# A change to a kernel

A Trainium2 kernel in Tile for eight cores. Each change is traced through the code before it is run; then its result is given, and at the end why.

## The inputs

The reference program's inputs, by name, type and shape, before any split over the cores:

~~~text
L0_attn_hidden_states: bfloat16 [2, 512, 512]
L0_attn_in_proj_w: bfloat16 [18560, 512]
L0_attn_conv_w: bfloat16 [10240, 1, 4]
L0_attn_conv_b: bfloat16 [10240]
L0_attn_dt_bias: bfloat16 [128]
L0_attn_A_log: bfloat16 [128]
L0_attn_D: bfloat16 [128]
L0_attn_norm_weight: bfloat16 [8192]
L0_attn_out_proj_w: bfloat16 [512, 8192]
L0_ffn_W_base: bfloat16 [512, 512]
L0_ffn_b_base: bfloat16 [512]
L0_ffn_W_router: bfloat16 [8, 512]
L0_ffn_A: bfloat16 [8, 16, 512]
L0_ffn_B: bfloat16 [8, 512, 16]
~~~

## The kernel

This version passes the check below. Parts that the changes do not touch are left out, as marked.

~~~python
from concourse import mybir
import concourse.bass as bass
F32 = mybir.dt.float32
BF = mybir.dt.bfloat16
ALU = mybir.AluOpType
ACT = mybir.ActivationFunctionType
AX = mybir.AxisListType
CORES = ("core_a", "core_b", "hbm")
GROUPS = [list(range(8))]
NB, L, D = 2, 512, 512
NT = 8
EPS = 1e-5
PE_PAIRS = (0,)
NA = 6
def input_shard_spec():
    return {
        "L0_attn_out_proj_w": (None, CORES),
        "L0_attn_dt_bias": (CORES,),
        "L0_attn_A_log": (CORES,),
        "L0_attn_D": (CORES,),
        "L0_attn_norm_weight": (CORES,),
    }
def kernel(tc, ins, outs):
    nc = tc.nc
    out = outs[0]
    x_d = ins["L0_attn_hidden_states"]
    w_d = ins["L0_attn_in_proj_w"]
    cw_d = ins["L0_attn_conv_w"]
    cb_d = ins["L0_attn_conv_b"]
    wo_d = ins["L0_attn_out_proj_w"]
    pid = nc.partition_id()
    import contextlib
    with contextlib.ExitStack() as st:
        cst = st.enter_context(tc.tile_pool(name="cst", bufs=1))
        w1 = st.enter_context(tc.tile_pool(name="w1", bufs=1))
        w2 = st.enter_context(tc.tile_pool(name="w2", bufs=2))
        psA = st.enter_context(tc.tile_pool(name="psA", bufs=2, space=bass.MemoryType.PSUM))
        psB = st.enter_context(tc.tile_pool(name="psB", bufs=2, space=bass.MemoryType.PSUM))
        def A_(shape=(128, 1024), dt=F32):
            return psA.tile(list(shape), dt, name="pA", tag="pA")
        psn = [0]
        def B_(shape=(128, 512), dt=F32, tag=None):
            if tag is None:
                tag = ("pB", "pT", "pB", "pO")[psn[0] % 4]
                psn[0] += 1
            return psB.tile(list(shape), dt, name=tag, tag=tag, bufs=2 if tag == "pB" else 1)
        def G_(shape=(128, 512), dt=F32):
            return B_(shape, dt, "pB")
        def T_(shape=(128, 512), dt=F32):
            return B_(shape, dt, "pT")
        def O_(shape=(128, 512), dt=F32):
            return B_(shape, dt, "pO")
        early = contextlib.ExitStack()
        stg = early.enter_context(tc.tile_pool(name="stg", bufs=3))
        ea = early.enter_context(tc.tile_pool(name="ea", bufs=1))
        ewk = early.enter_context(tc.tile_pool(name="ewk", bufs=2))
        x2d = x_d.rearrange("b l d -> (b l) d")
        xown = ea.tile([128, D], BF, name="xown")
        nc.sync.dma_start(out=xown[:], in_=x2d[bass.ds(pid * 128, 128), :])
        def wraw(src, n=4, pool=stg, tag="wraw"):
            t_ = pool.tile([128, n, 4 * D // n], BF, name="wraw", tag=tag)
            nc.sync.dma_start(out=t_[:], in_=src)
            return t_
        wbc = ea.tile([128, 2, D], BF, name="wbc")
        wdt = ea.tile([16, D], BF, name="wdt")
        nc.sync.dma_start(out=wbc[:, 0, :], in_=w_d[bass.ds(16384 + pid * 128, 128), :])
        nc.sync.dma_start(out=wbc[:, 1, :], in_=w_d[bass.ds(17408 + pid * 128, 128), :])
        cw = cst.tile([128, 10, 4], BF, name="cw")
        cbbc = cst.tile([128, 2], BF, name="cbbc")
        cbh = cst.tile([128, 8], BF, name="cbh")
        Dt = cst.tile([128, 8], BF, name="Dt")
        small = cst.tile([128, 3, 16], BF, name="small")
        cw2 = cw_d.rearrange("c o k -> c (o k)")
        nc.sync.dma_start(out=cw[:, 0, :], in_=cw2[bass.ds(8192 + pid * 128, 128), :])
        nc.sync.dma_start(out=cw[:, 1, :], in_=cw2[bass.ds(9216 + pid * 128, 128), :])
        nc.sync.dma_start(out=wdt[:], in_=w_d[bass.ds(18432 + pid * 16, 16), :])
        nc.sync.dma_start(out=cbbc[:, 0:1], in_=cb_d[bass.ds(8192 + pid * 128, 128)].unsqueeze(1))
        nc.sync.dma_start(out=cbbc[:, 1:2], in_=cb_d[bass.ds(9216 + pid * 128, 128)].unsqueeze(1))
        nc.sync.dma_start(out=small[:, 0, :], in_=ins["L0_attn_dt_bias"][:].unsqueeze(0).to_broadcast([128, 16]))
        nc.sync.dma_start(out=small[:, 1, :], in_=ins["L0_attn_A_log"][:].unsqueeze(0).to_broadcast([128, 16]))
        nc.sync.dma_start(out=cw[:, 2:10, :], in_=cw2[bass.ds(pid * 1024, 1024), :].rearrange("(t p) k -> p t k", p=128))
        wh = [wraw(w_d[bass.ds(8192 + pid * 1024, 512), :].rearrange("(t p) d -> p t d", p=128))]
        identf = ea.tile([128, 128], F32, name="identf")
        ident = cst.tile([128, 128], BF, name="ident")
        tri = ea.tile([128, 128], F32, name="tri")
        stri = ea.tile([128, 128], F32, name="stri")
        onesf = ea.tile([128, 128], F32, name="onesf")
        maskb = cst.tile([128, 128], BF, name="maskb")
        ones1 = cst.tile([1, 128], BF, name="ones1")
        onec = cst.tile([128, 1], BF, name="onec")
        mhalf = cst.tile([128, 8], F32, name="mhalf")
# ... lines 92 to 94 left out
        nc.gpsimd.affine_select(out=identf[:], in_=onesf[:], pattern=[[-1, 128]], compare_op=ALU.is_equal, fill=0.0, base=0, channel_multiplier=1)
        nc.gpsimd.affine_select(out=tri[:], in_=onesf[:], pattern=[[1, 128]], compare_op=ALU.is_ge, fill=0.0, base=0, channel_multiplier=-1)
        nc.gpsimd.affine_select(out=stri[:], in_=onesf[:], pattern=[[-1, 128]], compare_op=ALU.is_gt, fill=0.0, base=0, channel_multiplier=1)
        nc.vector.tensor_copy(out=maskb[:], in_=tri[:])
        nc.vector.memset(ones1[:], 1.0)
        nc.vector.memset(onec[:], 1.0)
        dg0 = ea.tile([128, 6, 4, 128], BF, name="dg0")
        DI = {0: 0, 1: 1}
        for p_ in PE_PAIRS:
            for j in range(2):
                DI[2 + 2 * p_ + j] = len(DI)
        dg = cst.tile([128, len(DI), 4, 128], BF, name="dg")
        def dgt(t):
            return dg[:, DI[t]] if t in DI else dg0[:, t - 4]
        def diag(t):
            for k in range(4):
                nc.vector.tensor_scalar(out=dgt(t)[:, k, :], in0=ident[:], scalar1=cw[:, t, k:k + 1], scalar2=None, op0=ALU.mult)
        xnA = cst.tile([128, 8, 512], BF, name="xnA")
        xnv = xnA[:].rearrange("p (b c) (k l) -> p b c k l", b=2, k=4)
        def xr(c, k):
            return xnv[:, :, c, k, :]
        def lnorm():
            s6 = ea.tile([128, 6], F32, name="s6")
            mv = ea.tile([128, 2], F32, name="mv")
            ve = ea.tile([128, 1], F32, name="ve")
            rs = ea.tile([128, 1], F32, name="rs")
            xn = ea.tile([128, D], BF, name="xn")
            xo = ea.tile([128, 512], BF, name="xo")
            nc.vector.bn_stats(out=s6[:], in_=xown[:])
            nc.vector.bn_aggr(out=mv[:], in_=s6[:])
            nc.vector.tensor_scalar(out=ve[:], in0=mv[:, 1:2], scalar1=EPS, scalar2=None, op0=ALU.add)
            nc.gpsimd.tensor_tensor(out=rs[:], in0=ve[:], in1=mhalf[:, 0:1], op=ALU.pow)
            nc.vector.tensor_scalar(out=xn[:], in0=xown[:], scalar1=mv[:, 0:1], scalar2=rs[:], op0=ALU.subtract, op1=ALU.mult)
            pt = B_((128, 512), BF)
            for k in range(4):
                last = nc.tensor.transpose(pt[:, k * 128:(k + 1) * 128], xn[:, k * 128:(k + 1) * 128], ident[:])
            xoi = nc.vector.tensor_copy(out=xo[:], in_=pt[:])
            with tc.collective(replica_groups=GROUPS, shared_outs=[xnA[:]], sems=1, stream="xn") as cc:
                inc = cc.remote_dma_broadcast_einops(xnA[:], xo[:], remote_sem=cc.sems[0], repeat="R p f -> S p R f")
                cc.wait_inc(cc.sems[0], inc, acquire=[xnA[:]])
            return last.ins, xoi.ins
        def wtrans(dst, src, n, pairs=2, ps=None, eng=None):
            for t0 in range(0, n, pairs):
                m = min(pairs, n - t0)
                pt = (ps or B_)((128, 4, m * 128), BF)
                for j in range(m):
                    for k in range(4):
                        nc.tensor.transpose(pt[:, k, j * 128:(j + 1) * 128], src[:, t0 + j, k * 128:(k + 1) * 128], ident[:])
                cp = (nc.scalar.copy if eng is nc.scalar else eng.tensor_copy if eng else nc.any.tensor_copy)(out=dst[:, :, t0 * 128:(t0 + m) * 128], in_=pt[:])
            return cp.ins
        wbcT = cst.tile([128, 4, 256], BF, name="wbcT")
        wdtT = ea.tile([128, 4, 16], BF, name="wdtT")
        whT = cst.tile([128, 4, 1024], BF, name="whT")
        wgT = cst.tile([128, 4, 1024], BF, name="wgT")
        woT = cst.tile([128, 8, 512], BF, name="woT")
        gat = [cst.tile([128, 8, 2, 256 if c in (0, 3) else 384], BF, name=f"gat{c}") for c in range(4)]
        pay = [None] * 4
        CO = 128
        BO = [128, 256, 256]
        hpbc = cst.tile([128, 2, 2, 132], BF, name="hpbc")
        nc.gpsimd.memset(hpbc[:, :, :, 0:4], 0.0)
        def bc_in(c):
            pay[c] = w2.tile([128, 2, 256 if c in (0, 3) else 384], BF, name="pay", tag="pay")
            pb = G_((128, 2, 2, 128))
            for t in range(2):
                for k in range(4):
                    nc.tensor.matmul(pb[:, t], lhsT=wbcT[:, k, t * 128:(t + 1) * 128], rhs=xr(c, k), start=(k == 0), stop=(k == 3))
            hp = hpbc
            if c > 0:
                nc.gpsimd.tensor_copy(out=hp[:, :, :, 0:4], in_=hp[:, :, :, 128:132])
            nc.vector.tensor_copy(out=hp[:, :, :, 4:132], in_=pb[:])
        bct = {}
        def bc_conv(c):
            hp = hpbc
            pcv = G_((128, 2, 2, 128))
            for t in range(2):
                for k in range(4):
                    nc.tensor.matmul(pcv[:, t], lhsT=dg[:, t, k, :], rhs=hp[:, t, :, k + 1:k + 129], start=(k == 0), stop=(k == 3))
            bT = w1.tile([128, 2, 128], BF, name="bT", tag="bT")
            cT = w1.tile([128, 2, 128], BF, name="cT", tag="cT")
            nc.scalar.activation(bT[:], pcv[:, 0], ACT.Silu, bias=cbbc[:, 0:1])
            nc.scalar.activation(cT[:], pcv[:, 1], ACT.Silu, bias=cbbc[:, 1:2])
            bct[c] = bT, cT
        def bc_out(c):
            bT, cT = bct[c]
            pg = G_((128, 2, 128))
            for b in range(2):
                nc.tensor.matmul(pg[:, b, :], lhsT=bT[:, b, :], rhs=cT[:, b, :], start=True, stop=True)
            nc.vector.tensor_tensor(out=pay[c][:, :, 0:128], in0=pg[:], in1=maskb[:].unsqueeze(1).to_broadcast([128, 2, 128]), op=ALU.mult)
            if c > 0:
                nc.gpsimd.tensor_copy(out=pay[c][:, :, CO:CO + 128], in_=cT[:])
            if c < 3:
                pt = G_((128, 2, 128), BF)
                for b in range(2):
                    nc.tensor.transpose(pt[:, b, :], bT[:, b, :], ident[:])
                nc.vector.tensor_copy(out=pay[c][:, :, BO[c]:BO[c] + 128], in_=pt[:])
            with tc.collective(replica_groups=GROUPS, shared_outs=[gat[c][:].rearrange("p r b f -> p r (b f)")], sems=1, stream=f"gat{c}") as cc:
                inc = cc.remote_dma_broadcast_einops(gat[c][:].rearrange("p r b f -> p r (b f)"), pay[c][:].rearrange("p b f -> p (b f)"), remote_sem=cc.sems[0], repeat="R p f -> S p R f")
                cc.wait_inc(cc.sems[0], inc, acquire=[gat[c][:].rearrange("p r b f -> p r (b f)")])
        hph = []
        for p_ in range(4):
            hph.append(cst.tile([128, 2, 2, 132], BF, name=f"hp{p_}"))
            nc.gpsimd.memset(hph[p_][:, :, :, 0:4], 0.0)
        hsT, sgT, hpc = [None] * 4, [None] * 4, {}
        def hs_in(c, p_):
            if hsT[c] is None:
                hsT[c] = w2.tile([128, 8, 2, 128], BF, name="hsT")
            t0 = 2 * p_
            ph = (A_ if c == 0 else G_)((128, 2, 2, 128))
            for j in range(2):
                for k in range(4):
                    nc.tensor.matmul(ph[:, j], lhsT=whT[:, k, (t0 + j) * 128:(t0 + j + 1) * 128], rhs=xr(c, k), start=(k == 0), stop=(k == 3))
            hp = hph[p_]
            if c > 0:
                nc.gpsimd.tensor_copy(out=hp[:, :, :, 0:4], in_=hp[:, :, :, 128:132])
            if c == 0 and p_ < 2:
                nc.vector.tensor_copy(out=hp[:, :, :, 4:132], in_=ph[:])
            else:
                nc.scalar.copy(hp[:, :, :, 4:132], ph[:])
        def hs_conv(c, p_):
            t0 = 2 * p_
            hp = hph[p_]
            if c == 0 or p_ in PE_PAIRS:
                pv = (A_ if c == 0 else G_)((128, 2, 2, 128))
                for j in range(2):
                    t = t0 + j
                    for k in range(4):
                        nc.tensor.matmul(pv[:, j], lhsT=dgt(2 + t)[:, k, :], rhs=hp[:, j, :, k + 1:k + 129], start=(k == 0), stop=(k == 3))
                    ai = nc.scalar.activation(hsT[c][:, t], pv[:, j], ACT.Silu, bias=cbh[:, t:t + 1])
            else:
                acc = w2.tile([128, 2, 2, 128], F32, name="acc")
                for j in range(2):
                    t = t0 + j
                    nc.vector.tensor_scalar(out=acc[:, j], in0=hp[:, j, :, 4:132], scalar1=cw[:, 2 + t, 3:4], scalar2=cbh[:, t:t + 1], op0=ALU.mult, op1=ALU.add)
                    for k in range(3):
                        nc.vector.scalar_tensor_tensor(out=acc[:, j], in0=hp[:, j, :, k + 1:k + 129], scalar=cw[:, 2 + t, k:k + 1], in1=acc[:, j], op0=ALU.mult, op1=ALU.add)
                ai = nc.scalar.activation(hsT[c][:, t0:t0 + 2], acc[:], ACT.Silu)
            return ai.ins
        def g_in(c, t0):
            if t0 == 0:
                sgT[c] = w2.tile([128, 8, 2, 128], BF, name="sgT")
            n = 2
            pgt = G_((128, n, 2, 128))
            for j in range(n):
                for k in range(4):
                    nc.tensor.matmul(pgt[:, j], lhsT=wgT[:, k, (t0 + j) * 128:(t0 + j + 1) * 128], rhs=xr(c, k), start=(k == 0), stop=(k == 3))
            return nc.scalar.activation(sgT[c][:, t0:t0 + n], pgt[:], ACT.Silu).ins
        LT = cst.tile([128, NT, 2, 2, 128], BF, name="LT")
        RB = [cst.tile([128, 2, 8, 128], BF, name=f"rb{n}") for n in range(2)]
        mks = []
        for k in range(2):
            mk = ea.tile([128, 128], BF, name=f"mk{k}")
            nc.gpsimd.affine_select(out=mk[:], in_=onesf[:], pattern=[[1, 128]], compare_op=ALU.is_gt, fill=0.0, base=64 - 64 * k, channel_multiplier=-1)
            mks.append(mk)
        dl0 = ea.tile([128, 8], F32, name="dl0")
        delta = ea.tile([128, 8], BF, name="delta")
        nc.gpsimd.affine_select(out=dl0[:], in_=onesf[:, 0:8], pattern=[[-3, 8]], compare_op=ALU.is_ge, fill=0.0, base=-24, channel_multiplier=1)
        nc.gpsimd.affine_select(out=delta[:], in_=dl0[:], pattern=[[3, 8]], compare_op=ALU.is_ge, fill=0.0, base=26, channel_multiplier=-1)
        dmask = ea.tile([128, 8], BF, name="dmask")
        nc.gpsimd.affine_select(out=dl0[:], in_=onesf[:, 0:8], pattern=[[-3, 8]], compare_op=ALU.is_ge, fill=0.0, base=0, channel_multiplier=1)
        nc.gpsimd.affine_select(out=dmask[:], in_=dl0[:], pattern=[[3, 8]], compare_op=ALU.is_ge, fill=0.0, base=2, channel_multiplier=-1)
        negi = ea.tile([128, 64], BF, name="negi")
        nc.gpsimd.affine_select(out=negi[:], in_=onesf[:, 0:64], pattern=[[-1, 64]], compare_op=ALU.is_equal, fill=0.0, base=-64, channel_multiplier=1)
        nc.gpsimd.tensor_scalar(out=negi[64:128, :], in0=negi[64:128, :], scalar1=-1.0e30, scalar2=None, op0=ALU.mult)
        def seg_consts():
            for k in range(2):
                nc.vector.tensor_copy(out=LT[64:128, :, :, k, :].rearrange("p c r s -> p (c r) s"), in_=mks[k][64:128, :].unsqueeze(1).to_broadcast([64, 2 * NT, 128]))
            for n in range(2):
                for r in range(2):
                    nc.gpsimd.tensor_copy(out=RB[n][0:64, r], in_=delta[0:64, :].unsqueeze(2).to_broadcast([64, 8, 128]))
                    nc.gpsimd.tensor_copy(out=RB[n][64:128, r].rearrange("p h (k l) -> p (h k) l", k=2), in_=negi[64:128, :].unsqueeze(1).to_broadcast([64, 16, 64]))
        expA = ea.tile([128, 16], F32, name="expA")
# ... lines 267 to 275 left out
        junk = ea.tile([1, 8], BF, name="junk")
        jd = nc.sync.dma_start(out=junk[:], in_=xnA[0:1, :, 0])
        with tc.issue_after(jd.ins):
# ... lines 279 to 283 left out
            woall = cst.tile([128, 4, 1024], BF, name="woall")
# ... lines 285 to 287 left out
            nw = cst.tile([128, 8], BF, name="nw")
            nc.sync.dma_start(out=nw[:], in_=ins["L0_attn_norm_weight"][:].rearrange("(t p) -> p t", p=128))
            wa = cst.tile([128, D], BF, name="wa")
            nc.sync.dma_start(out=wa[:], in_=ins["L0_ffn_A"].rearrange("e r d -> (e r) d"))
            wrb = cst.tile([40, D], BF, name="wrb")
# ... lines 293 to 295 left out
            wB = cst.tile([128, 4, 8, 16], BF, name="wB")
            for e in range(8):
                nc.sync.dma_start(out=wB[:, :, e, :], in_=ins["L0_ffn_B"][e].rearrange("(t p) r -> p t r", p=128))
            xres = [cst.tile([96, D], BF, name="xresA"), cst.tile([32, D], BF, name="xresB")]
# ... lines 300 to 304 left out
        with tc.issue_after(wbci):
            nc.scalar.activation(expA[:], small[:, 1, :], ACT.Exp)
            spj = ea.tile([128, 1], F32, name="spj")
# ... lines 308 to 318 left out
        dtr = ea.tile([128, NT, 16], F32, name="dtr")
        nc.vector.tensor_tensor(out=dtr[:], in0=pdt[:], in1=small[:, 0, :].unsqueeze(1).to_broadcast([128, NT, 16]), op=ALU.add)
        wst = cst.tile([128, NT, 16], F32, name="wst")
        dts = wst
        nc.scalar.activation(dts[:], dtr[:], ACT.Softplus)
        dtc = ea.tile([128, NT, 16], F32, name="dtc")
        nc.vector.tensor_scalar(out=dtc[:], in0=dts[:], scalar1=1e-19, scalar2=None, op0=ALU.max)
        lnd = ea.tile([128, NT, 16], F32, name="lnd")
        lndi = nc.scalar.activation(lnd[:], dtc[:], ACT.Ln)
        dtA = ea.tile([128, NT, 16], F32, name="dtA")
# ... lines 329 to 348 left out
        ex = cst.tile([128, 3, NT, 16], F32, name="ex")
# ... lines 350 to 352 left out
        dramp = st.enter_context(tc.tile_pool(name="dramp", bufs=1, space=bass.MemoryType.DRAM))
        sdod = dramp.tile([128, 128], BF, name="sdod")
        def sdo_out():
            sdob = w1.tile([128, 128], BF, name="sdob", tag="bT")
            sdot = w1.tile([128, 128], BF, name="sdot", tag="cT")
            nc.gpsimd.tensor_copy(out=sdob[:], in_=ex[:, 0].rearrange("p c h -> p (c h)"))
            pt = B_((128, 128), BF)
            nc.tensor.transpose(pt[:], sdob[:], ident[:])
            nc.vector.tensor_copy(out=sdot[:], in_=pt[:])
            nc.sync.dma_start(out=sdod[:], in_=sdot[:])
# ... lines 363 to 366 left out
        vv = ea.tile([128, NT, 16], F32, name="vv")
        nc.vector.tensor_tensor(out=vv[:], in0=lnd[:], in1=acs, op=ALU.subtract)
        TL = ea.tile([128, NT, 2, 64], BF, name="TL")
        TR = ea.tile([128, NT, 2, 8, 3], BF, name="TR")
        nc.gpsimd.memset(TL[:], 0.0)
        nc.gpsimd.memset(TL[:, :, :, 0:24], 1.0)
        for (eng, T, src) in ((nc.vector, TL[:, :, :, 24:48].rearrange("p c r (h j) -> p c r h j", j=3), vv[:]), (nc.gpsimd, TR[:], acs)):
            v4 = src.rearrange("p c (r h) -> p c r h", r=2)
            r1 = ewk.tile([128, NT, 2, 8], F32, name="r1")
            r2 = ewk.tile([128, NT, 2, 8], F32, name="r2")
            eng.tensor_copy(out=T[:, :, :, :, 0], in_=v4)
            eng.tensor_tensor(out=r1[:], in0=v4, in1=T[:, :, :, :, 0], op=ALU.subtract)
            eng.tensor_copy(out=T[:, :, :, :, 1], in_=r1[:])
            eng.tensor_tensor(out=r2[:], in0=r1[:], in1=T[:, :, :, :, 1], op=ALU.subtract)
            eng.tensor_copy(out=T[:, :, :, :, 2], in_=r2[:])
        TRt = cst.tile([24, NT, 2, 128], BF, name="TRt")
        def ltr(i0, i1):
# ... lines 384 to 388 left out
            nc.vector.tensor_copy(out=LT[0:64, i0:i1, :, 0, :], in_=pt[:])
            (nc.scalar.copy if i0 else nc.vector.tensor_copy)(LT[0:64, i0:i1, :, 1, :], pt[:])
            pt = O_((24, n, 2, 128), BF)
            for i in range(n):
# ... lines 393 to 395 left out
        def rbload(i):
            rb = RB[i % 2]
            for h in range(8):
                nc.sync.dma_start(out=rb[3 * h:3 * h + 3, :, h, :], in_=TRt[3 * h:3 * h + 3, i, :, :])
        ltr(0, 2)
        for i in range(2):
            for r in range(2):
                (nc.gpsimd if i + r else nc.vector).tensor_tensor(out=RB[i][0:24, r], in0=TRt[:, i, r, :].unsqueeze(1).to_broadcast([24, 8, 128]), in1=dmask[0:24, :].unsqueeze(2).to_broadcast([24, 8, 128]), op=ALU.mult)
        for i0 in (2, 4, 6):
            ltr(i0, i0 + 2)
        for q in range(2):
            wtrans(wgT[:, :, q * 512:(q + 1) * 512], wg[q], 4, ps=G_, eng=nc.vector)
        dD = cst.tile([128, 8, 128], BF, name="dD")
        for t in range(8):
            nc.vector.tensor_scalar(out=dD[:, t, :], in0=ident[:], scalar1=Dt[:, t:t + 1], scalar2=None, op0=ALU.mult)
        d16f = cst.tile([128, 16], F32, name="d16f")
        nc.vector.tensor_reduce(out=d16f[:], in_=identf[:].rearrange("p (j h) -> p h j", h=16), axis=AX.X, op=ALU.add)
        sel = cst.tile([128, 6, 96], BF, name="sel")
        iota8 = cst.tile([128, 8], mybir.dt.uint32, name="iota8")
        wbT = cst.tile([128, 4, 512], BF, name="wbT")
        waT = cst.tile([128, 4, 136], BF, name="waT")
        wBT = cst.tile([128, 512], BF, name="wBT")
        xresT = [cst.tile([128, 4, 96], BF, name="xresTA"), cst.tile([128, 4, 32], BF, name="xresTB")]
        def ffn_c0():
            nc.gpsimd.memset(sel[:], 0.0)
            for u in range(6):
                nc.gpsimd.tensor_copy(out=sel[:, u, (u % 2) * 48 + (u // 2) * 16:(u % 2) * 48 + (u // 2) * 16 + 16], in_=d16f[:])
            nc.gpsimd.iota(iota8[:], pattern=[[1, 8]], base=0, channel_multiplier=0, allow_small_or_imprecise_dtypes=True)
        def ffn_cen(w_, n_, p0=0):
            s6 = wk.tile([128, 6], F32, name="s6w")
            mvw = wk.tile([128, 2], F32, name="mvw")
            nc.vector.bn_stats(out=s6[p0:p0 + n_], in_=w_)
            nc.vector.bn_aggr(out=mvw[p0:p0 + n_], in_=s6[p0:p0 + n_])
            nc.vector.tensor_scalar(out=w_, in0=w_, scalar1=mvw[p0:p0 + n_, 0:1], scalar2=None, op0=ALU.subtract)
        def ffn_w0(h):
            for t in (2 * h, 2 * h + 1):
                ffn_cen(wb[:, t, :], 128)
            wtrans(wbT[:, :, h * 256:(h + 1) * 256], wb[:, 2 * h:2 * h + 2, :], 2, ps=G_, eng=nc.vector)
        def ffn_w1():
            ffn_cen(wa[:], 128)
            ffn_cen(wr, 8, 32)
            pt = G_((128, 4, 136), BF)
            for k in range(4):
                nc.tensor.transpose(pt[:, k, 0:128], wa[:, k * 128:(k + 1) * 128], ident[:])
                nc.tensor.transpose(pt[:, k, 128:136], wr[:, k * 128:(k + 1) * 128], ident[32:40, 32:40])
            nc.vector.tensor_copy(out=waT[:], in_=pt[:])
        def ffn_w2():
            for q, n in ((0, 96), (1, 32)):
                pt = G_((128, 4, n), BF)
                for k in range(4):
                    nc.tensor.transpose(pt[:, k, :], xres[q][:, k * 128:(k + 1) * 128], ident[0:n, 0:n])
                nc.vector.tensor_copy(out=xresT[q][:], in_=pt[:])
            pt = G_((128, 512), BF)
            for t in range(4):
                nc.tensor.transpose(pt[:, t * 128:(t + 1) * 128], wB[:, t].rearrange("p e r -> p (e r)"), ident[:])
            nc.vector.tensor_copy(out=wBT[:], in_=pt[:])
        early.close()
        wk = st.enter_context(tc.tile_pool(name="wk", bufs=2, reuse_waits="tile"))
        l1 = st.enter_context(tc.tile_pool(name="l1", bufs=1, reuse_waits="tile"))
        nwf = cst.tile([128, 8], F32, name="nwf")
        nc.gpsimd.tensor_copy(out=nwf[:], in_=nw[:])
        def wo_t(t):
            pt = O_((128, 512), BF)
            for q in range(4):
                nc.tensor.transpose(pt[:, q * 128:(q + 1) * 128], woall[:, q, t * 128:(t + 1) * 128], ident[:])
            if t % 2:
                nc.vector.tensor_scalar(out=woT[:, t, :], in0=pt[:], scalar1=nw[:, t:t + 1], scalar2=None, op0=ALU.mult)
            else:
                nc.scalar.mul(woT[:, t, :], pt[:], nwf[:, t:t + 1])
        recv = [l1.tile([128, 6, 512], BF, name="recvA"), l1.tile([128, 2, 512], BF, name="recvB")]
        prev = [None, None]
        U = [dict() for _ in range(NT + 1)]
        def seg(i, r):
            c, b = divmod(i, 2)
            rb = RB[i % 2]
            if r == 0:
                U[i]["M"] = wk.tile([128, 16, 128], BF, name="M")
            M = U[i]["M"]
# ... lines 474 to 476 left out
            Lm = wk.tile([128, 8, 128], BF, name="Lm")
# ... lines 478 to 480 left out
        def hstok(i):
            c, b = divmod(i, 2)
            pT = T_((128, 8, 128), BF)
            for t in range(8):
                nc.tensor.transpose(pT[:, t, :], hsT[c][:, t, b, :], ident[:])
            hs = wk.tile([128, 1024], BF, name="hs")
            nc.any.tensor_copy(out=hs[:], in_=pT[:].rearrange("p t c -> p (t c)"))
            U[i]["hs"] = hs
            if i:
                xweight(i)
        def xweight(i):
            c, b = divmod(i, 2)
            hs = U[i]["hs"]
            if c < 3:
                xw = l1.tile([128, 1024], BF, name="xw", tag="xw")
                nc.gpsimd.tensor_tensor(out=xw[:].rearrange("p (g r q) -> p g r q", g=8, r=2), in0=hs[:].rearrange("p (r g q) -> p g r q", r=2, g=8), in1=wst[:, i, :].rearrange("p (r g) -> p g r", r=2).unsqueeze(3).to_broadcast([128, 8, 2, 64]), op=ALU.mult)
                U[i]["xw"] = xw
        def cscale(i):
            c, b = divmod(i, 2)
            if c == 0:
                return
            cs = wk.tile([128, 2, 8, 128], BF, name="cs")
            nc.sync.dma_start(out=cs[:].rearrange("p r g l -> p (r g l)"), in_=sdod[i * 16:(i + 1) * 16, :].rearrange("h l -> (h l)").unsqueeze(0).to_broadcast([128, 2048]))
            for r in range(2):
                (nc.gpsimd if r == 0 else nc.vector).tensor_tensor(out=cs[:, r], in0=gat[c][:, :, b, CO:CO + 128], in1=cs[:, r], op=ALU.mult)
            U[i]["cs"] = cs
        def ydiag(i):
            c, b = divmod(i, 2)
            hs, M = U[i]["hs"], U[i]["M"]
            py = A_((128, 8, 128))
            for h in range(16):
                o = (h % 2) * 64
                nc.tensor.matmul(py[o:o + 64, h // 2, :], lhsT=hs[:, h * 64:(h + 1) * 64], rhs=M[:, h, :], start=(h % 8 < 2), stop=False, skip_group_check=True)
            if c > 0:
                cs = U[i]["cs"]
                for h in range(16):
                    o = (h % 2) * 64
                    r, g = divmod(h, 8)
                    nc.tensor.matmul(py[o:o + 64, h // 2, :], lhsT=prev[b][:, g * 128 + r * 64:g * 128 + r * 64 + 64], rhs=cs[:, r, g, :], start=False, stop=False, skip_group_check=True)
            for t in range(8):
                nc.tensor.matmul(py[:, t, :], lhsT=dD[:, t, :], rhs=hsT[c][:, t, b, :], start=False, stop=(t % 4 == 3), skip_group_check=True)
            xg = wk.tile([128, 8, 128], BF, name="xg")
            U[i]["xgi"] = nc.vector.tensor_tensor(out=xg[:].rearrange("p t (s a) -> p t a s", a=16), in0=py[:].rearrange("p t (a s) -> p t a s", s=8), in1=sgT[c][:, :, b, :].rearrange("p t (a s) -> p t a s", s=8), op=ALU.mult).ins
            U[i]["xg"] = xg
            sq = l1.tile([128, 8, 128], BF, name="sq", tag="xw" if i == 7 else "sq")
            (nc.gpsimd if i < 7 else nc.vector).tensor_tensor(out=sq[:], in0=xg[:], in1=xg[:], op=ALU.mult)
            U[i]["sq"] = sq
        def states(i):
            c, b = divmod(i, 2)
            if c == 3:
                return
            xw = U[i]["xw"]
            pss = A_()
            for g in range(8):
                nc.tensor.matmul(pss[:, g * 128:(g + 1) * 128], lhsT=gat[c][:, g, b, BO[c]:BO[c] + 128], rhs=xw[:, g * 128:(g + 1) * 128], start=True, stop=True)
            if c == 0:
                prev[b] = l1.tile([128, 1024], BF, name=f"prev{b}")
                nc.any.tensor_copy(out=prev[b][:], in_=pss[:])
            else:
                pv = prev[b][:].rearrange("p (g r q) -> p g r q", g=8, r=2)
                nc.gpsimd.tensor_tensor(out=pv, in0=pv, in1=dec[:, i, :].rearrange("p (r g) -> p g r", r=2).unsqueeze(3).to_broadcast([128, 8, 2, 64]), op=ALU.mult)
                nc.vector.tensor_tensor(out=prev[b][:], in0=pss[:], in1=prev[b][:], op=ALU.add)
        def outp(i):
            q, uu = (0, i) if i < NA else (1, i - NA)
            xg, sq = U[i]["xg"], U[i]["sq"]
            pq = (T_ if i > 5 else O_)((128, 512))
            pout = G_((128, 512)) if i == 6 else None
            def proj():
                for t in range(8):
                    lm = nc.tensor.matmul(pout[:], lhsT=xg[:, t, :], rhs=woT[:, t, :], start=(t == 0), stop=(t == 7))
                return lm
            if i == 6:
                lm = proj()
            for t in range(8):
                nc.tensor.matmul(pq[:, 0:1], lhsT=sq[:, t, :], rhs=onec[:], start=(t == 0), stop=(t == 7))
            vr = wk.tile([128, 1], F32, name="vr")
            nc.vector.tensor_scalar(out=vr[:], in0=pq[:, 0:1], scalar1=1.0 / 1024, scalar2=EPS, op0=ALU.mult, op1=ALU.add)
            rr = wk.tile([128, 1], F32, name="rr")
            nc.gpsimd.tensor_tensor(out=rr[:], in0=vr[:], in1=mhalf[:, 0:1], op=ALU.pow)
            if i != 6:
                pout = O_((128, 512))
                lm = proj()
            part = wk.tile([128, 512], BF, name="part")
            U[i]["last"] = (lm.ins, nc.scalar.mul(part[:], pout[:], rr[:]).ins)
            with tc.collective(replica_groups=GROUPS, shared_outs=[recv[q][:, uu, :]], sems=1, stream=f"a2a{i}") as cc:
                inc = cc.remote_dma_broadcast_einops(recv[q][:, uu, :], part[:], remote_sem=cc.sems[0], rearrange="R (S a) d -> S (R a) d", sizes={"a": 16})
                cc.wait_inc(cc.sems[0], inc, acquire=[recv[q][:, uu, :]])
        def ffn(q, nu):
            n = nu * 16
            cb = G_((128, 512))
            prT = cb[:, 0:4 * n].rearrange("p (k n) -> p k n", k=4)
            for u in range(nu):
                o = (u % 2) * (nu * 8) + (u // 2) * 16
                for k in range(4):
                    nc.tensor.matmul(prT[:, k, o:o + 16], lhsT=recv[q][:, u, k * 128:(k + 1) * 128], rhs=sel[:, 0, 0:16], start=True, stop=True)
            x1T = l1.tile([128, 4, n], BF, name="x1T")
            nc.vector.tensor_tensor(out=x1T[:], in0=prT, in1=xresT[q][:], op=ALU.add)
            pr = (O_ if q else A_)((n, 512))[:]
            pf = (T_ if q else A_)((n, 512))[:]
            nc.tensor.matmul(pr, lhsT=ident[0:n, 0:n], rhs=xres[q][:], start=True, stop=False, skip_group_check=True)
            for u in range(nu):
                nc.tensor.matmul(pr, lhsT=sel[:, u * (1 + q), 0:n], rhs=recv[q][:, u, :], start=False, stop=False, skip_group_check=True)
            pa = (cb if q else G_((128, 512)))[:, 4 * n * q:4 * n * q + 264]
            for k in range(4):
                nc.tensor.matmul(pa[0:n, 256:264], lhsT=x1T[:, k, :], rhs=waT[:, k, 128:136], start=(k == 0), stop=(k == 3))
            for k in range(4):
                nc.tensor.matmul(pa[:, 0:n], lhsT=waT[:, k, 0:128], rhs=x1T[:, k, :], start=(k == 0), stop=(k == 3))
            s6 = l1.tile([n, 6], F32, name=f"s6f{q}")
            mv = l1.tile([n, 2], F32, name=f"mvf{q}")
            nc.vector.bn_stats(out=s6[:], in_=pr)
            nc.vector.bn_aggr(out=mv[:], in_=s6[:])
            ve = l1.tile([n, 1], F32, name=f"vef{q}")
            rs = l1.tile([n, 1], F32, name=f"rsf{q}")
            nc.vector.tensor_scalar(out=ve[:], in0=mv[:, 1:2], scalar1=EPS, scalar2=None, op0=ALU.add)
            nc.gpsimd.tensor_tensor(out=rs[:], in0=ve[:], in1=mhalf[0:n, 0:1], op=ALU.pow)
            nc.tensor.matmul(pr, lhsT=ones1[:, 0:n], rhs=bbc, start=False, stop=True, skip_group_check=True)
            yield
            lg = pa[0:n, 256:264]
            m8 = l1.tile([n, 8], F32, name=f"m8{q}")
            i8 = l1.tile([n, 8], mybir.dt.uint32, name=f"i8{q}")
            nc.vector.max(out=m8[:], in_=lg)
            nc.vector.max_index(i8[:], m8[:], lg)
            dd = l1.tile([n, 1], F32, name=f"dd{q}")
            nc.vector.tensor_tensor(out=dd[:], in0=m8[:, 1:2], in1=m8[:, 0:1], op=ALU.subtract)
            oh = l1.tile([n, 2, 8], F32, name=f"oh{q}")
            nc.vector.tensor_tensor(out=oh[:], in0=iota8[0:n, :].unsqueeze(1).to_broadcast([n, 2, 8]), in1=i8[:, 0:2].unsqueeze(2).to_broadcast([n, 2, 8]), op=ALU.is_equal)
            hT = l1.tile([128, n], F32, name=f"hT{q}")
            nc.scalar.copy(hT[:], pa[:, 0:n])
            ee = l1.tile([n, 1], F32, name=f"ee{q}")
            nc.scalar.activation(ee[:], dd[:], ACT.Exp, scale=rs[:])
            for k in range(4):
                nc.tensor.matmul(pf, lhsT=x1T[:, k, :], rhs=wbT[:, k, :], start=(k == 0), stop=False, skip_group_check=True)
            yield
            sc = l1.tile([n, 1], F32, name=f"sc{q}")
            nc.vector.tensor_scalar(out=sc[:], in0=ee[:], scalar1=1.0, scalar2=None, op0=ALU.add)
            w8 = l1.tile([n, 8], F32, name=f"w8{q}")
            nc.vector.scalar_tensor_tensor(out=w8[:], in0=oh[:, 1, :], scalar=ee[:], in1=oh[:, 0, :], op0=ALU.mult, op1=ALU.add)
            nc.vector.reciprocal(sc[:], sc[:])
            cmb = l1.tile([n, 8, 16], BF, name=f"cmb{q}")
            nc.vector.tensor_scalar(out=cmb[:], in0=w8[:].unsqueeze(2).to_broadcast([n, 8, 16]), scalar1=sc[:], scalar2=2.0, op0=ALU.mult, op1=ALU.mult)
            pc2 = pa[:, 128:128 + n]
            nc.tensor.matmul(pc2, lhsT=cmb[:].rearrange("p e r -> p (e r)"), rhs=ident[0:n, 0:n], start=True, stop=True)
            hwT = l1.tile([128, n], BF, name=f"hwT{q}")
            nc.vector.tensor_tensor(out=hwT[:], in0=pc2, in1=hT[:], op=ALU.mult)
            nc.tensor.matmul(pf, lhsT=hwT[:], rhs=wBT[:], start=False, stop=True, skip_group_check=True)
            x1 = l1.tile([n, 512], F32, name="x1f", tag="sq")
            nc.scalar.copy(x1[:], pr)
            yield
            oo = l1.tile([n, 512], BF, name="oo") if q == 0 else wk.tile([128, 512], BF, name="part")[0:n]
            nc.vector.scalar_tensor_tensor(out=oo[:], in0=pf, scalar=rs[:], in1=x1[:], op0=ALU.mult, op1=ALU.add)
            oall = woall[q * 96:q * 96 + n].rearrange("p t (s d) -> p (t s) d", s=2)
            with tc.collective(replica_groups=GROUPS, shared_outs=[oall], sems=1, stream=f"out{q}") as cc:
                inc = cc.remote_dma_broadcast_einops(oall, oo[:], remote_sem=cc.sems[0], repeat="R p f -> S p R f")
                cc.wait_inc(cc.sems[0], inc, acquire=[oall])
            for b in range(NB):
                (nc.scalar if b else nc.sync).dma_start(out=out[b].rearrange("(m r) d -> m (r d)", r=8)[48 * q:48 * q + n // 2, :], in_=oall[b * n // 2:(b + 1) * n // 2].rearrange("m r d -> m (r d)"))
        def bg(i):
            c = i // 2 + 1
            if c > 3:
                return [None] * 5
            def beh(f, *a):
                with tc.issue_after(exl):
                    return f(*a)
            if i % 2 == 0:
                return [lambda: (hs_in(c, 1), bc_in(c)),
                        lambda: (beh(hs_conv, c, 1), hs_in(c, 0), beh(bc_conv, c)),
                        lambda: (hs_in(c, 2), beh(hs_conv, c, 0), bc_out(c)),
                        lambda: (beh(hs_conv, c, 2), hs_in(c, 3))]
            return [lambda: hs_conv(c, 3), lambda: g_in(c, 0), lambda: g_in(c, 2), lambda: g_in(c, 4), lambda: g_in(c, 6)]
        hstok(0)
        with tc.issue_after(hsi):
            seg(0, 0)
            seg(0, 1)
            nc.scalar.activation(ex[:], ex[:], ACT.Exp)
            seg(1, 0)
            exl = seg(1, 1)
        nc.vector.tensor_tensor(out=wst[:], in0=ex[:, 1], in1=wst[:], op=ALU.mult)
        xweight(0)
        with tc.issue_after(exl):
# ... lines 660 to 662 left out
        for i in range(6):
            todo = bg(i)
            done = []
            def step(n=1):
                for _ in range(n):
                    f = todo.pop(0)
                    if f:
                        done.append(f())
            rbload(i + 2)
            ydiag(i)
            if i % 2 == 0:
# ... lines 674 to 686 left out
                step()
            else:
                step()
                outp(i - 1)
# ... lines 691 to 694 left out
                hstok(i + 1)
                with tc.issue_after(done[0]), tc.issue_after(done[-1]):
                    seg(i + 1, 0)
                    outp(i)
                    seg(i + 1, 1)
                    if i == 5:
# ... lines 701 to 703 left out
                        cscale(7)
            with tc.issue_after(U[i]["xgi"]):
                if i in (1, 2):
                    ffn_w0(i - 1)
# ... lines 708 to 710 left out
                    ffn_w2()
        ydiag(6)
        ydiag(7)
        outp(6)
        outp(7)
        f0, f1 = ffn(0, NA), ffn(1, NT - NA)
        for f, last in ((f0, False), (f0, False), (f1, True), (f0, False), (f1, True), (f1, True), (f0, False), (f1, True)):
            with tc.issue_after(U[7]["last"][0]), tc.issue_after(U[7]["last"][last]):
                next(f, None)
~~~

## The check

Each version is built for the chip and then run in the instruction-level simulator with its race detector on. The run must end, and the outputs must be finite and agree with the reference within bounds. A version can fail by a data race, a semaphore race, a deadlock, NaN or inf, wrong values, a read of memory that it has not written, or a refusal by the build. The simulator fills memory that was never written with NaN and refuses most reads of bytes that still belong to an earlier tile. Tile gives a tile its slot at its first write; tiles of one tag take their slots in the order in which the code first writes them, while other ready work may be reordered; a deadlock over slots is found when the kernel is built.

## Change 1, to the kernel above

~~~diff
--- before.py
+++ after.py
@@ -10,7 +10,7 @@
 NB, L, D = 2, 512, 512
 NT = 8
 EPS = 1e-5
-PE_PAIRS = (0,)
+POOL_PAIRS = (0,)
 NA = 6
 def input_shard_spec():
     return {
@@ -65,6 +65,7 @@
         wdt = ea.tile([16, D], BF, name="wdt")
         nc.sync.dma_start(out=wbc[:, 0, :], in_=w_d[bass.ds(16384 + pid * 128, 128), :])
         nc.sync.dma_start(out=wbc[:, 1, :], in_=w_d[bass.ds(17408 + pid * 128, 128), :])
+        wh = [wraw(w_d[bass.ds(8192 + pid * 1024, 512), :].rearrange("(t p) d -> p t d", p=128))]
         cw = cst.tile([128, 10, 4], BF, name="cw")
         cbbc = cst.tile([128, 2], BF, name="cbbc")
         cbh = cst.tile([128, 8], BF, name="cbh")
@@ -79,7 +80,6 @@
         nc.sync.dma_start(out=small[:, 0, :], in_=ins["L0_attn_dt_bias"][:].unsqueeze(0).to_broadcast([128, 16]))
         nc.sync.dma_start(out=small[:, 1, :], in_=ins["L0_attn_A_log"][:].unsqueeze(0).to_broadcast([128, 16]))
         nc.sync.dma_start(out=cw[:, 2:10, :], in_=cw2[bass.ds(pid * 1024, 1024), :].rearrange("(t p) k -> p t k", p=128))
-        wh = [wraw(w_d[bass.ds(8192 + pid * 1024, 512), :].rearrange("(t p) d -> p t d", p=128))]
         identf = ea.tile([128, 128], F32, name="identf")
         ident = cst.tile([128, 128], BF, name="ident")
         tri = ea.tile([128, 128], F32, name="tri")
@@ -98,14 +98,11 @@
         nc.vector.tensor_copy(out=maskb[:], in_=tri[:])
         nc.vector.memset(ones1[:], 1.0)
         nc.vector.memset(onec[:], 1.0)
-        dg0 = ea.tile([128, 6, 4, 128], BF, name="dg0")
+        dg0 = ea.tile([128, 8, 4, 128], BF, name="dg0")
         DI = {0: 0, 1: 1}
-        for p_ in PE_PAIRS:
-            for j in range(2):
-                DI[2 + 2 * p_ + j] = len(DI)
         dg = cst.tile([128, len(DI), 4, 128], BF, name="dg")
         def dgt(t):
-            return dg[:, DI[t]] if t in DI else dg0[:, t - 4]
+            return dg[:, DI[t]] if t in DI else dg0[:, t - 2]
         def diag(t):
             for k in range(4):
                 nc.vector.tensor_scalar(out=dgt(t)[:, k, :], in0=ident[:], scalar1=cw[:, t, k:k + 1], scalar2=None, op0=ALU.mult)
@@ -214,20 +211,27 @@
         def hs_conv(c, p_):
             t0 = 2 * p_
             hp = hph[p_]
-            if c == 0 or p_ in PE_PAIRS:
-                pv = (A_ if c == 0 else G_)((128, 2, 2, 128))
+            if c == 0:
+                pv = A_((128, 2, 2, 128))
                 for j in range(2):
                     t = t0 + j
                     for k in range(4):
                         nc.tensor.matmul(pv[:, j], lhsT=dgt(2 + t)[:, k, :], rhs=hp[:, j, :, k + 1:k + 129], start=(k == 0), stop=(k == 3))
                     ai = nc.scalar.activation(hsT[c][:, t], pv[:, j], ACT.Silu, bias=cbh[:, t:t + 1])
             else:
-                acc = w2.tile([128, 2, 2, 128], F32, name="acc")
+                pool = p_ in POOL_PAIRS
+                acc = (w1 if pool else w2).tile([128, 2, 2, 128], F32, name="acc")
                 for j in range(2):
                     t = t0 + j
-                    nc.vector.tensor_scalar(out=acc[:, j], in0=hp[:, j, :, 4:132], scalar1=cw[:, 2 + t, 3:4], scalar2=cbh[:, t:t + 1], op0=ALU.mult, op1=ALU.add)
+                    eng = nc.gpsimd if pool else nc.vector
+                    eng.tensor_scalar(out=acc[:, j], in0=hp[:, j, :, 4:132], scalar1=cw[:, 2 + t, 3:4], scalar2=cbh[:, t:t + 1], op0=ALU.mult, op1=ALU.add)
                     for k in range(3):
-                        nc.vector.scalar_tensor_tensor(out=acc[:, j], in0=hp[:, j, :, k + 1:k + 129], scalar=cw[:, 2 + t, k:k + 1], in1=acc[:, j], op0=ALU.mult, op1=ALU.add)
+                        if pool:
+                            tap = w1.tile([128, 2, 128], F32, name="tap")
+                            eng.tensor_scalar(out=tap[:], in0=hp[:, j, :, k + 1:k + 129], scalar1=cw[:, 2 + t, k:k + 1], scalar2=None, op0=ALU.mult)
+                            eng.tensor_tensor(out=acc[:, j], in0=acc[:, j], in1=tap[:], op=ALU.add)
+                        else:
+                            eng.scalar_tensor_tensor(out=acc[:, j], in0=hp[:, j, :, k + 1:k + 129], scalar=cw[:, 2 + t, k:k + 1], in1=acc[:, j], op0=ALU.mult, op1=ALU.add)
                 ai = nc.scalar.activation(hsT[c][:, t0:t0 + 2], acc[:], ACT.Silu)
             return ai.ins
         def g_in(c, t0):
@@ -523,7 +527,10 @@
             U[i]["xgi"] = nc.vector.tensor_tensor(out=xg[:].rearrange("p t (s a) -> p t a s", a=16), in0=py[:].rearrange("p t (a s) -> p t a s", s=8), in1=sgT[c][:, :, b, :].rearrange("p t (a s) -> p t a s", s=8), op=ALU.mult).ins
             U[i]["xg"] = xg
             sq = l1.tile([128, 8, 128], BF, name="sq", tag="xw" if i == 7 else "sq")
-            (nc.gpsimd if i < 7 else nc.vector).tensor_tensor(out=sq[:], in0=xg[:], in1=xg[:], op=ALU.mult)
+            if i == 7:
+                nc.vector.tensor_tensor(out=sq[:], in0=xg[:], in1=xg[:], op=ALU.mult)
+            else:
+                nc.scalar.square(sq[:], xg[:])
             U[i]["sq"] = sq
         def states(i):
             c, b = divmod(i, 2)
@@ -587,7 +594,8 @@
                 nc.tensor.matmul(pa[:, 0:n], lhsT=waT[:, k, 0:128], rhs=x1T[:, k, :], start=(k == 0), stop=(k == 3))
             s6 = l1.tile([n, 6], F32, name=f"s6f{q}")
             mv = l1.tile([n, 2], F32, name=f"mvf{q}")
-            nc.vector.bn_stats(out=s6[:], in_=pr)
+            with tc.issue_after(U[8]["cmb"]) if q else contextlib.nullcontext():
+                nc.vector.bn_stats(out=s6[:], in_=pr)
             nc.vector.bn_aggr(out=mv[:], in_=s6[:])
             ve = l1.tile([n, 1], F32, name=f"vef{q}")
             rs = l1.tile([n, 1], F32, name=f"rsf{q}")
@@ -609,7 +617,8 @@
             ee = l1.tile([n, 1], F32, name=f"ee{q}")
             nc.scalar.activation(ee[:], dd[:], ACT.Exp, scale=rs[:])
             for k in range(4):
-                nc.tensor.matmul(pf, lhsT=x1T[:, k, :], rhs=wbT[:, k, :], start=(k == 0), stop=False, skip_group_check=True)
+                with tc.issue_after(U[8]["pl"]) if q else contextlib.nullcontext():
+                    nc.tensor.matmul(pf, lhsT=x1T[:, k, :], rhs=wbT[:, k, :], start=(k == 0), stop=False, skip_group_check=True)
             yield
             sc = l1.tile([n, 1], F32, name=f"sc{q}")
             nc.vector.tensor_scalar(out=sc[:], in0=ee[:], scalar1=1.0, scalar2=None, op0=ALU.add)
@@ -617,12 +626,12 @@
             nc.vector.scalar_tensor_tensor(out=w8[:], in0=oh[:, 1, :], scalar=ee[:], in1=oh[:, 0, :], op0=ALU.mult, op1=ALU.add)
             nc.vector.reciprocal(sc[:], sc[:])
             cmb = l1.tile([n, 8, 16], BF, name=f"cmb{q}")
-            nc.vector.tensor_scalar(out=cmb[:], in0=w8[:].unsqueeze(2).to_broadcast([n, 8, 16]), scalar1=sc[:], scalar2=2.0, op0=ALU.mult, op1=ALU.mult)
+            U[8 - q]["cmb"] = nc.vector.tensor_scalar(out=cmb[:], in0=w8[:].unsqueeze(2).to_broadcast([n, 8, 16]), scalar1=sc[:], scalar2=2.0, op0=ALU.mult, op1=ALU.mult).ins
             pc2 = pa[:, 128:128 + n]
             nc.tensor.matmul(pc2, lhsT=cmb[:].rearrange("p e r -> p (e r)"), rhs=ident[0:n, 0:n], start=True, stop=True)
             hwT = l1.tile([128, n], BF, name=f"hwT{q}")
             nc.vector.tensor_tensor(out=hwT[:], in0=pc2, in1=hT[:], op=ALU.mult)
-            nc.tensor.matmul(pf, lhsT=hwT[:], rhs=wBT[:], start=False, stop=True, skip_group_check=True)
+            U[8 - q]["pl"] = nc.tensor.matmul(pf, lhsT=hwT[:], rhs=wBT[:], start=False, stop=True, skip_group_check=True).ins
             x1 = l1.tile([n, 512], F32, name="x1f", tag="sq")
             nc.scalar.copy(x1[:], pr)
             yield
@@ -714,6 +723,6 @@
         outp(6)
         outp(7)
         f0, f1 = ffn(0, NA), ffn(1, NT - NA)
-        for f, last in ((f0, False), (f0, False), (f1, True), (f0, False), (f1, True), (f1, True), (f0, False), (f1, True)):
+        for f, last in ((f0, False), (f0, False), (f0, False), (f0, False), (f1, True), (f1, True), (f1, True), (f1, True)):
             with tc.issue_after(U[7]["last"][0]), tc.issue_after(U[7]["last"][last]):
                 next(f, None)
~~~

### Trace

1. The diff, hunk by hunk.
 - `PE_PAIRS` becomes `POOL_PAIRS`, same value `(0,)`.
 - The first `wh = [wraw(...)]` load moves ahead of the `cw` loads (pool `stg`, tag `wraw`).
 - `dg0` grows from 6 to 8 entries (pool `ea`), `dg` shrinks from 4 to 2 (`cst`), and `dgt` indexes `t - 2`.
 - `hs_conv`: for c > 0, pair 0 leaves TensorE and a `pB` bank for GpSimd, with new `w1` tags `acc` and `tap`.
 - `sq` for i < 7 moves from GpSimd to ScalarE.
 - `ffn`: second-pass `bn_stats` and `pf` matmuls are issued after instructions stored in `U[8]`.
 - The last loop runs all of `f0`, then all of `f1`.

2. The moved load. `wh` is the first printed `wraw` call in both orders, so its slot among the three of `stg` does not change. Its source is an input, its tile is new, and nothing between the old and new places names `wh`. The sync queue only carries the loads in another order; readers wait on their own tile. Nothing to follow here.

3. Diagonals. Is every index written and still alive? `DI = {0: 0, 1: 1}`, so t = 0, 1 use `dg[:, 0..1]`, as `bc_conv` reads through `dg[:, t, k, :]`. For t = 2..9, `dg0[:, t - 2]` gives 0..7 of 8. `diag` and `hs_conv` both go through `dgt`, so writer and reader agree. `dg0` dies at `early.close()`. After it, `bg(i)` uses c = i // 2 + 1, which is 1 or more, and `if c == 0:` is the only branch with `dgt`. The calls for c = 0 and of `diag` are in left-out lines.

4. The GpSimd convolution, c = 1, p_ = 0, by hand.
 - j = 0: `tensor_scalar` writes `acc[:, 0]` from `hp[:, 0, :, 4:132]` times `cw[:, 2, 3:4]` plus `cbh[:, 0:1]`; then k = 0, 1, 2 write `tap` and add it into `acc`.
 - j = 1 does the same with `cw[:, 3, ...]`. Columns k+1..k+128 of 132 stay in range.
 - Taps 0..3 cover the same windows as the removed matmuls, where k = 3 read 4:132. The bias moves from the activation into the first operation, as the vector branch already has it, and the final Silu carries none. The values agree, in fp32.

5. Operands for GpSimd. `hp`, `cw`, `cbh`, `acc` and `tap` are all SBUF, so the PSUM ban is not met. The two pointer scalars are both bf16; the Trainium skill's page on the Vector engine asks that two such scalars share a dtype. For pointer scalars on GpSimd the skill does not say; a small doubt remains.

6. Do GpSimd instructions that follow each other on `acc` and `tap` race? Each core owns sixteen partitions, and every operation reads the partitions it writes, so no core reads what another wrote. Tile also tracks the tiles. `tap` has one slot written six times per call; each release comes after an add that stands earlier on the same engine. `acc` in `w1` has one slot, used at c = 1, 2, 3, released by the Silu. The Silu waits for `acc`, the `exl` edge and, from c = 2 on, a slot of `hsT`, whose readers stand earlier in the code, so no slot cycle is visible.

7. `hp` reuse. The next chunk's `hs_in(c, 0)` copies columns 128:132 to 0:4 on GpSimd and rewrites 4:132 from ScalarE. The GpSimd taps are readers of that tile, so these writes wait for them through tracked dependences.

8. `sq` on ScalarE. Can its slot block ScalarE for ever? Tag `sq` has one slot. For i = 1, `ydiag(1)` writes it before `outp(0)` appears in the code, and the release is `outp(0)`'s matmuls. Those need `sq(0)`, `xg(0)` and a `pO` bank. Bank holders are cleared by earlier copies, and `part` of tile 0 needs ScalarE after them. Instructions of other tags may be placed ahead of a `sq` without a slot, and no printed `issue_after` edge puts `outp(0)` behind `sq(1)`. Middle trip i = 3 repeats this with `outp(2)`. For i = 7 the vector branch and tag `xw` are unchanged. Square is one of ScalarE's functions and both operands are SBUF.

9. `U[8]`. `U` has `NT + 1` = 9 dicts, so index 8 exists. With q = 0, `U[8 - q]` stores `cmb` and `pl`; with q = 1 it writes `U[7]`, under keys that do not touch `"last"`. The new loop runs `f0` to its fourth part before `f1` starts, so both keys exist when read. Each `with` closes before a `yield`. The edges are VectorE to VectorE and TensorE to TensorE, from first-pass work that needs nothing of the second pass.

10. PSUM and SBUF rings at the end. PSUM is taken in `f0` part 1 (`cb`, `pr`, `pf`, `pa`) and `f1` part 1 (`cb`, `pr`, `pf`), the same order as before. `x1f` in tag `sq`: `f0`'s reader `oo` now precedes `f1`'s write in the code. `x1T`: `f0`'s last reader is the `pf` matmul of part 2, before `f1` starts. `part` for q = 1 takes its turn after `outp(7)`.

11. The `out0` collective now stands before `f1`. Does its wait need `f1` on any core? Each core sends `oo` from `f0` alone, and `a2a6` and `a2a7` were sent in `outp`. Delay is possible, a cycle is not visible.

12. Space. `w1` gains 2048 + 1024 B, `cst` loses 2048: net +1024 B in the late phase, which is the larger one (`early` holds about 37 KB printed). With 32-byte rounding, printed tiles only: `cst` 130656, `w1` 4096, `w2` 2 × 11776 = 23552, `wk` 2 × 15488 = 30976, `l1` 20224. Sum 209504 B, against about 208 KiB = 212992 B by the skill's SBUF page: 3488 B free.

13. A correction to that margin: `wb` is read after `early.close()` but allocated in left-out lines. If it is a separate bf16 tile of four 512-wide rows, it adds 4096 B and the sum is 213600, some 608 B over that approximate figure. Rounding of small tiles alone accounts for about 640 B, so the total cannot be decided to the byte.

14. Weighing. No certain fault follows from the printed lines. The riskiest new access is the GpSimd chain on one-slot `acc` and `tap`, closed by Tile's tracking of the tiles and the Silu release. The serious remaining doubt is a build refusal for SBUF space, with the bf16 pointer scalars on GpSimd a smaller one. The forecast is a pass, with space as the likeliest way to be wrong.

Verdict before the run: it passes the check (chance of passing: 62 in 100).

### Result

The version was refused by the build.

~~~text
ValueError: Not enough space for pool "l1" with 19.75 kb per partition, max_allocated=0 in MemoryType.SB. There was 19 kb per partition left
Pool allocated at kernel.py:518
~~~

## Trying a fix

Step 13 found this overrun. The message's 19.75 kb is step 12's 20224 B for `l1`; 19 kb is 19456 B, so 768 B are missing. The change's net 1024 B causes it. Moving only pair 0's `acc` onto `w2`'s existing tag frees 2048 B and keeps float32 GpSimd taps.

~~~diff
--- before.py
+++ after.py
@@ -221,5 +221,5 @@
             else:
                 pool = p_ in POOL_PAIRS
-                acc = (w1 if pool else w2).tile([128, 2, 2, 128], F32, name="acc")
+                acc = w2.tile([128, 2, 2, 128], F32, name="acc")
                 for j in range(2):
                     t = t0 + j
~~~

Removing `w1`'s 2048 B `acc` leaves 21504 B where `l1` needs 20224 B, 1280 B spare. The two `w2` slots now serve all four pairs, so pairs 2 and 3 each wait for the Silu of an earlier pair. None of these Silus needs a later pair, so no slot cycle is visible. The bf16 pointer scalars on GpSimd and the reordered `ffn` parts have not yet been run and could hide a second fault; a pass remains likelier. Chance of passing: 77 in 100.

The patched version passed the check.

The pass confirms that the space now suffices and that the shared two-slot ring builds and runs without a race; it was not run on a chip. It does not measure the forecast's 1280 B of spare, which takes 19 kb as exact. The patch cures the fault for the check. It gives up pair 0's own `acc` slot: pair 0 now shares two slots with the other pairs, so their first writes can wait for pair 0's Silu, and from c = 2 on pair 0's first write can wait for another pair's.

## Why change 1 failed

The rule that decides is the message's: a pool must fit whole in the bytes per partition that the pools still open leave. The skill's SBUF page gives about 208 KiB usable. Before the change a spare of 256 B, if the reported space is exact, protected `l1`. The larger `dg0` does not count, because `early.close()` frees `ea` before `l1` opens.

On a chip. The build refuses this version, so no program exists and nothing reaches a chip.

The trace in hindsight. Steps 12 to 14 went wrong. Step 12 wrote "3488 B free" without `wb`, though `ffn_w0` reads `wb[:, t, :]` after `early.close()`. Step 13 added it and came out 608 B over, then dropped this because "Rounding of small tiles alone accounts for about 640 B". Padding is real occupancy, and the 20224 B for `l1`, which equals the message's figure, includes it.

Less the net growth of 1024 B, step 13's total is 212576 B, which fits about 208 KiB as the passing kernel must; with the growth it does not. That comparison pointed to refusal before the run, and step 14 still forecast a pass. If 19 kb and 208 KiB are both exact, the message implies 160 B more than the total with `wb`.

Step 5's doubt about bf16 pointer scalars on GpSimd did not come true: those lines stand unchanged in the patched version, which passed. Step 10 was loose in saying that `pf` takes its PSUM in part 1: its first write, which gives it its slot, is the matmul of part 2. The order of first writes within each tag is still unchanged, so its conclusion holds.

To carry over. When a change moves a buffer into another pool in a kernel that nearly fills SBUF, add up the pools open together in padded bytes, include tiles known only from their reads, and compare the total before and after with the capacity. A total over the limit with the change and under it without is evidence for a refusal.
